# Tensor-engine clock keeping: filler matmuls in idle stretches of the attention and routing pipeline, and wider router products in the shared output bank

A Trainium2 kernel in raw Bass, reviewed for correctness before it was run.

## The reference

~~~python
import numpy as np
import jax
import jax.numpy as jnp
def _softmax(x, axis=-1):
    return jax.nn.softmax(x, axis=axis)
def _gelu(x):
    return jax.nn.gelu(x, approximate=True)
def _silu(x):
    return jax.nn.silu(x)
def _sigmoid(x):
    return jax.nn.sigmoid(x)
def _layernorm(x, axis=-1, eps=1e-05):
    m = jnp.mean(x, axis=axis, keepdims=True)
    v = jnp.var(x, axis=axis, keepdims=True)
    return (x - m) / jnp.sqrt(v + eps)
def _scatter_add(tgt, idx, src, axis=0):
    return tgt.at[idx].add(src)
def _segment_sum(src, seg, n):
    return jax.ops.segment_sum(src, seg, n)
kernel_name = 'mk_seq_preln_d1_jaxref_r8_724a04'
def setup_inputs(seed: int=0):
    np.random.seed(seed)
    _w = jnp.asarray
    def _L0_attn_setup():
        import jax, jax.numpy as jnp
        import numpy as np
        B, S, D, H = (4, 1024, 128, 16)
        HD = D // H
        def elu_feature_map(x):
            return jax.nn.elu(x) + 1.0
        key = jax.random.key(seed)
        k1, k2, k3 = jax.random.split(key, 3)
        x = jax.random.normal(k1, (B, S, D), dtype=jnp.float32)
        w_qkv = jax.random.normal(k2, (3 * D, D), dtype=jnp.float32) * D ** (-0.5)
        w_out = jax.random.normal(k3, (D, D), dtype=jnp.float32) * D ** (-0.5)
        return {'x': x, 'w_qkv': w_qkv, 'w_out': w_out}
    _L0_attn_in = _L0_attn_setup()
    def _L0_ffn_setup():
        import jax, jax.numpy as jnp
        import numpy as np
        import math
        B, S, H, I, E = (4, 256, 128, 512, 8)
        TOP_K = 2
        CAPACITY_FACTOR = 1.25
        key = jax.random.key(seed)
        k1, k2, k3, k4, k5 = jax.random.split(key, 5)
        x = jax.random.normal(k1, (B, S, H), dtype=jnp.float32)
        W_router = jax.random.normal(k2, (E, H), dtype=jnp.float32) * (1.0 / math.sqrt(H))
        b_router = jnp.zeros((E,), dtype=jnp.float32)
        experts_inter = jax.random.normal(k3, (E, H, I), dtype=jnp.float32) * 0.02
        experts_out = jax.random.normal(k4, (E, I, H), dtype=jnp.float32) * 0.02
        return {'x': x, 'W_router': W_router, 'b_router': b_router, 'experts_inter': experts_inter, 'experts_out': experts_out}
    _L0_ffn_in = _L0_ffn_setup()
    _d = {'L0_attn_x': _L0_attn_in['x'], 'L0_attn_w_qkv': _L0_attn_in['w_qkv'], 'L0_attn_w_out': _L0_attn_in['w_out'], 'L0_ffn_W_router': _L0_ffn_in['W_router'], 'L0_ffn_b_router': _L0_ffn_in['b_router'], 'L0_ffn_experts_inter': _L0_ffn_in['experts_inter'], 'L0_ffn_experts_out': _L0_ffn_in['experts_out']}
    _x0 = _d['L0_attn_x']
    _d['L0_attn_x'] = jax.random.normal(jax.random.fold_in(jax.random.key(seed), 1), (8, 1024, 128), dtype=_x0.dtype)
    del _x0
    return _d
def reference(L0_attn_x, L0_attn_w_qkv, L0_attn_w_out, L0_ffn_W_router, L0_ffn_b_router, L0_ffn_experts_inter, L0_ffn_experts_out):
    def _L0_attn_ref(x, w_qkv, w_out):
        import jax, jax.numpy as jnp
        import numpy as np
        B, S, D, H = (4, 1024, 128, 16)
        HD = D // H
        def elu_feature_map(x):
            return jax.nn.elu(x) + 1.0
        Bv, Sv, Dv = x.shape
        qkv = (x @ w_qkv.T).reshape(Bv, Sv, 3, H, HD)
        qkv = jnp.transpose(qkv, (2, 0, 3, 1, 4))
        q, k, v = (qkv[0], qkv[1], qkv[2])
        q = elu_feature_map(q)
        k = elu_feature_map(k)
        kv = jnp.einsum('bhsd,bhse->bhde', k, v)
        out = jnp.einsum('bhsd,bhde->bhse', q, kv)
        k_sum = k.sum(axis=2)
        normalizer = jnp.einsum('bhsd,bhd->bhs', q, k_sum)[..., None]
        normalizer = jnp.maximum(normalizer, 1e-06)
        out = (out / normalizer).transpose(0, 2, 1, 3).reshape(Bv, Sv, Dv)
        return out @ w_out.T
    def _L0_ffn_ref(x, W_router, b_router, experts_inter, experts_out):
        import jax, jax.numpy as jnp
        import numpy as np
        import math
        B, S, H, I, E = (4, 256, 128, 512, 8)
        TOP_K = 2
        CAPACITY_FACTOR = 1.25
        b, s, h = x.shape
        e = experts_inter.shape[0]
        T = b * s
        capacity = math.ceil(T / e * CAPACITY_FACTOR)
        x_flat = x.reshape(T, h)
        logits = x_flat @ W_router.T + b_router
        weights_flat = jax.nn.softmax(logits, axis=-1)
        top_vals, top_idx = jax.lax.top_k(weights_flat, TOP_K)
        topk_flat = jnp.zeros_like(weights_flat).at[jnp.arange(T)[:, None], top_idx].set(top_vals)
        routing_mask = (topk_flat > 0).astype(jnp.int32)
        order = jnp.argsort(-routing_mask, axis=0, stable=True)
        sorted_mask = jnp.take_along_axis(routing_mask, order, axis=0)
        sorted_mask = sorted_mask[:capacity]
        sorted_idx = order[:capacity]
        used_tokens = (sorted_idx * sorted_mask).reshape(-1)
        mask_flat = sorted_mask.reshape(-1).astype(x.dtype)
        inputs_tokens = x_flat[used_tokens] * mask_flat[:, None]
        inputs_tokens = inputs_tokens.reshape(capacity, e, h)
        inputs_weights = jnp.take_along_axis(topk_flat, sorted_idx, axis=0)
        hmid = jnp.einsum('ceh,ehi->cei', inputs_tokens, experts_inter)
        hmid = jax.nn.relu(hmid)
        out = jnp.einsum('cei,eih->ceh', hmid, experts_out)
        out = out * inputs_weights[:, :, None]
        combined = jnp.zeros((T, h), dtype=x.dtype).at[used_tokens].add(out.reshape(-1, h))
        return combined.reshape(b, s, h)
    x = L0_attn_x
    x = x + _L0_attn_ref(_layernorm(x, axis=-1), L0_attn_w_qkv, L0_attn_w_out)
    x = x + _L0_ffn_ref(_layernorm(x, axis=-1), L0_ffn_W_router, L0_ffn_b_router, L0_ffn_experts_inter, L0_ffn_experts_out)
    return x
_drawn_inputs = setup_inputs
def setup_inputs(seed=0):
    import zlib
    import numpy as np
    out = dict(_drawn_inputs(seed))
    spreads = {'L0_ffn_b_router': (0.0, 0.8)}
    factors = {'L0_ffn_experts_inter': 2.682}
    for name, (base, spread) in spreads.items():
        noise = np.random.default_rng([zlib.crc32(name.encode()), seed]).standard_normal(out[name].shape)
        drawn = base * np.exp(spread * noise) if base else spread * noise
        out[name] = jnp.asarray(drawn.astype(out[name].dtype))
    for name, factor in factors.items():
        out[name] = (out[name] * factor).astype(out[name].dtype)
    return out
~~~

## The kernel before

This version passed the check below.

Parts that the change does not touch are left out, as marked.

~~~python
from contextlib import ExitStack
import concourse.bass as bass
from concourse import mybir
F32 = mybir.dt.float32
F32R = mybir.dt.float32r
BF16 = mybir.dt.bfloat16
I32 = mybir.dt.int32
U32 = mybir.dt.uint32
ALU = mybir.AluOpType
ACT = mybir.ActivationFunctionType
AX = mybir.AxisListType
P = 128
HEADS = 16
TOP = 2
LN_EPS = 1e-5
NORM_MIN = 1e-6
ON_QUEUE = 16
HEAD_WARM = (14, 8)
FAR = 16384.0
class Seq:
    def __init__(self, n, parity, half):
        self.n, self.u, self.half = n, parity, half
    @staticmethod
    def fixed(n):
        return Seq(n, n % 2, n // 2)
    def shift(self, k):
        if isinstance(self.n, int):
            return Seq.fixed(self.n + k)
        v = self.u + k
        return Seq(self.n + k, v % 2, self.half + v // 2)
def wait(eng, sem, value, most=None):
    if isinstance(value, int):
        if most is not None:
            value = min(value, most)
        if value <= 0:
            return
    eng.wait_ge(sem, value)
class Chain:
    def __init__(self, eng, sem, per, first=0):
        self.eng, self.sem, self.per, self.first = eng, sem, per, first
    def begin(self, b):
        self.base, self.j = (b.n - self.first) * self.per, 0
    def tick(self, ins):
        self.j += 1
        assert self.j <= self.per
        ins.then_inc(self.sem, 1)
        return self.j
    def after(self, j):
        self.eng.wait_ge(self.sem, self.base + j)
    def link(self, ins):
        self.after(self.tick(ins))
    def end(self):
        assert self.j == self.per, (self.j, self.per)
def moe_layer(nc, x, w_qkv, w_out, w_router, b_router, w_inter, w_exp_out, out):
    NB, S, D = x.shape
    E, _, I = w_inter.shape
    TILES = S // P
    CH = 2
    TC = TILES // CH
    HD = D // HEADS
    CAP = -(-NB * S * 5 // (E * 4))
    ET = CAP // P
    PAIR = 2
    NCH = ET // PAIR
    IB = I // P
    PAY = D + 2 * E
    ROWS = NB * S * TOP
    ON = D + HEADS
    AHEAD = 2
    CHUNKS = E * NCH
    KEPT = 16
    EARLY = 4
    assert D == P and CAP % P == 0 and ET % PAIR == 0 and TC * P == 512
    x_v = x.rearrange("b (p t) d -> b p t d", p=P)
    out_v = out.rearrange("b (p t) d -> b p t d", p=P)
    shares = nc.dram_tensor("shares", [ROWS, D], F32).ap()
    shares_v = shares.rearrange("(b p t) d -> b p (t d)", b=NB, p=P)
    places = nc.dram_tensor("places", [E * CAP, PAY], F32).ap()
    blank_v = places.rearrange("(e p t) c -> e p (t c)", e=E, p=P)
    places_v = places.rearrange("(e m p t) c -> e m p (t c)", e=E, m=NCH, p=P)
    w2_v = w_exp_out.rearrange("e (c p) h -> e p c h", p=P)
    with ExitStack() as ctx:
        def sb(name, shape, dt=F32):
            return ctx.enter_context(nc.sbuf_tensor(name, shape, dt))
        def sem(name):
            return ctx.enter_context(nc.semaphore(name))
        bank = [ctx.enter_context(nc.psum_tensor(f"bank{i}", [P, 512], F32)) for i in range(8)]
        ident = sb("ident", [P, P])
        ident_bf = sb("ident_bf", [P, P], BF16)
        before = sb("before", [P, P], BF16)
        ones_bf = sb("ones_bf", [P, P], BF16)
        head_mask = sb("head_mask", [P, HEADS, HD])
        head_sel = sb("head_sel", [P, HEADS])
        number_e = sb("number_e", [P, TILES, E])
        base_e = sb("base_e", [P, TILES, E])
        bias_e = sb("bias_e", [P, E])
        w_t = sb("w_t", [P, 4, P])
        wr_t = sb("wr_t", [P, E])
        minus_one = sb("minus_one", [P, 1])
        pair_id = sb("pair_id", [P, NB, TILES])
        xs = sb("xs", [P, NB, TILES, PAY])
        stats = sb("stats", [P, AHEAD + NB, 2 * TILES, 6])
        ln = sb("ln", [P, 2, 10, 2 * TILES])
        g_sb = sb("g_sb", [P, D + 1])
        gt_sb = sb("gt_sb", [P, D])
        kvn = sb("kvn", [P, ON])
        nrm = sb("nrm", [P, CH, TC * HEADS])
        rnrm = sb("rnrm", [P, CH, TC * HEADS])
        logit = sb("logit", [P, TILES, E])
        top_val = sb("top_val", [P, TILES, 8])
        top_idx = sb("top_idx", [P, TILES, 8], U32)
        expo = sb("expo", [P, TILES, E])
        total = sb("total", [P, 3, TILES])
        chosen = sb("chosen", [P, TOP, TILES, E])
        either = sb("either", [P, TILES, E])
        taken = sb("taken", [P, E])
        base_m = sb("base_m", [P, TILES, E])
        over = sb("over", [P, TILES, E])
        place = sb("place", [P, TILES, E])
        place_k = sb("place_k", [P, TOP, TILES, E])
        mask_bf = sb("mask_bf", [P, TILES, E], BF16)
        seen = sb("seen", [P, NB + 1, E], BF16)
        choice = sb("choice", [P, TOP, TILES])
        spot = sb("spot", [P, NB, TOP, TILES], I32)
        limit = sb("limit", [P, NCH])
        needs = sb("needs", [P, NCH, E], I32)
        ends = sb("ends", [P, NB - 1], I32)
        rows = sb("rows", [P, E, PAIR, PAY])
        w2 = sb("w2", [P, 2, IB, D])
        row_tokens = sb("row_tokens", [P, KEPT, PAIR], I32)
        with nc.sbuf_tensor("pair_late", [P, NB - EARLY, TILES, TOP, D], F32) as pair_late:
            pass
        w1_hl = [sb(f"w1_{h}", [P, E, I], F32R) for h in ("hi", "lo")]
        w2_hl = [sb(f"w2_{h}", [P, E, IB, D], F32R) for h in ("hi", "lo")]
        with nc.sbuf_tensor("x1t", [P, CH, 512], F32) as x1t:
            pass
        rt_hl = [sb(f"rt_{h}", [P, 2, PAIR * P], F32R) for h in ("hi", "lo")]
        with nc.sbuf_tensor("w_raw", [P, 4, P], F32) as w_raw:
            pass
        with nc.sbuf_tensor("short", [P, NCH, E, NB - 1], F32) as short, \
                nc.sbuf_tensor("late", [P, NCH, E], F32) as late, \
                nc.sbuf_tensor("not_full", [P, NB - 1, E], F32) as not_full, \
                nc.sbuf_tensor("last_chunk", [P, NB - 1, E], F32) as last_chunk, \
                nc.sbuf_tensor("last_of", [P, NB - 1], F32) as last_of:
            pass
        yt = sb("yt", [P, 2, PAIR * P])
        with nc.sbuf_tensor("w1", [P, E, I], F32) as w1:
            pass
        hid_hl = [sb(f"hid_{h}", [P, 2, IB, PAIR * P], F32R) for h in ("hi", "lo")]
        with nc.sbuf_tensor("empty", [P, ET, PAY], F32) as empty, \
                nc.sbuf_tensor("zeros", [P, TILES * TOP * D], F32) as zeros, \
                nc.sbuf_tensor("wr_raw", [E, P], F32) as wr_raw, \
                nc.sbuf_tensor("wr_raw_t", [P, E], F32) as wr_raw_t, \
                nc.sbuf_tensor("ones_f", [P, P], F32) as ones_f, \
                nc.sbuf_tensor("centre", [P, P], F32) as centre:
            pass
        yo = sb("yo", [P, KEPT, PAIR, D])
        with nc.sbuf_tensor("pair_early", [P, EARLY, TILES, TOP, D], F32) as pair_early:
# ... lines 159 to 213 left out
        pair_summed, out_ready, out_stored = sem("pair_summed"), sem("out_ready"), sem("out_stored")
        b_t0, b_t1, b_k, b_q, b_g, b_o0, b_o1, b_y = bank
        o_bank = [b_o0, b_o1]
        def k_bank(s, c):
            return b_o0 if c == 1 and isinstance(s.n, int) and s.n == 0 else b_k
        b_t = [b_t0, b_t1]
        GT0, KV0 = 160, 320
        POS0 = TILES * E
# ... lines 222 to 254 left out
        def _(sp):
# ... lines 256 to 261 left out
            sp.dma_start(wr_raw[:], w_router).then_inc(w_in, ON_QUEUE)
            sp.dma_start(bias_e[:], b_router.rearrange("(a e) -> a e", a=1).to_broadcast([P, E])).then_inc(wr_in, ON_QUEUE)
            load_x(Seq.fixed(1))
            with sp.Fori(1, NB // 2) as i:
# ... lines 266 to 302 left out
        def _(pool):
# ... lines 304 to 324 left out
            g.iota(number_e[:], pattern=[[0, TILES], [1, E]], base=0, channel_multiplier=0,
                   allow_small_or_imprecise_dtypes=True).then_inc(const_done, 1)
            g.iota(base_e[:], pattern=[[0, TILES], [CAP, E]], base=int(FAR), channel_multiplier=0,
                   allow_small_or_imprecise_dtypes=True).then_inc(const_done, 1)
            g.iota(pair_id[:], pattern=[[TOP * S, NB], [TOP, TILES]], base=0, channel_multiplier=TOP * TILES,
                   allow_small_or_imprecise_dtypes=True).then_inc(payload_ids, 1)
            g.iota(limit[:], pattern=[[PAIR * P, NCH]], base=PAIR * P, channel_multiplier=0,
                   allow_small_or_imprecise_dtypes=True).then_inc(limits_set, 1)
            def arrived(b):
                pool.wait_ge(sent[b], TILES * TOP * ON_QUEUE)
# ... lines 335 to 406 left out
        def _(pe):
            mm, turn = nc.tensor.matmul, nc.tensor.transpose
            pe.wait_ge(const_done, 8)
            pe.wait_ge(w_in, 3 * ON_QUEUE)
            for c in range(4):
                turn(b_t0[:, c * P:(c + 1) * P], w_raw[:, c, :], ident[:])
            turn(b_t1[:, 0:E], wr_raw[:], ident[0:E, 0:E]).then_inc(w_turned, 1)
            def plus_one(b_out):
                mm(b_out[:].rearrange("p (k n) -> p k n", n=P), ones_bf[0:1, :],
                   ones_bf[0:1, :].rearrange("p (a n) -> p a n", a=1).to_broadcast([1, TC, P]), start=True, stop=False)
            def turn_x(s, c):
                pe.wait_ge(xn_ready, s.n * CH + (c + 1))
                wait(pe, x1t_ready[c], s.n - 1)
                for k in range(TC):
                    ins = turn(b_t[c][:, k * P:(k + 1) * P], xn[:, s.u, c * TC + k, 0:D], ident[:])
                ins.then_inc(x_turned[c], 1)
            def make_k(s, c):
                pe.wait_ge(xt_ready[c], s.n + 1)
                b = k_bank(s, c)
                if b is b_k:
                    wait(pe, phik_ready, s.n * CH + c)
                plus_one(b)
                for k in range(TC):
                    ins = mm(b[:, k * P:(k + 1) * P], xt[:, c, k * P:(k + 1) * P], w_t[:, 1, :],
                             start=False, stop=(k == TC - 1))
                ins.then_inc(k_made, 1)
            def make_q(s, c):
                pe.wait_ge(xt_ready[c], s.n + 1)
                wait(pe, phiq_ready, s.n * CH + c)
                plus_one(b_q)
                mm(b_q[:], w_t[:, 0, :], xt[:, c, :], start=False, stop=True).then_inc(q_made, 1)
            def make_g(s, c):
                pe.wait_ge(phik_ready, s.n * CH + (c + 1))
                if c == 0:
                    wait(pe, kvn_ready, s.n)
                for k in range(TC):
                    ins = mm(b_g[:, 0:D + 1], phik[:, c, k * P:(k + 1) * P], xn[:, s.u, c * TC + k, :],
                             start=(c == 0 and k == 0), stop=(c == 1 and k == TC - 1))
                ins.then_inc(g_made if c else g_half, 1)
            def turn_g(s):
                pe.wait_ge(g_kept, s.n + 1)
                turn(b_g[:, GT0:GT0 + P], g_sb[:, 0:D], ident[:]).then_inc(g_turned, 1)
            def make_kv(s):
                pe.wait_ge(gt_kept, s.n + 1)
                mm(b_g[:, KV0:KV0 + P], gt_sb[:], w_t[:, 2, :], start=True, stop=True).then_inc(kv_made, 1)
            def make_o(s, c):
                if c == 0:
                    pe.wait_ge(kvn_ready, s.n + 1)
                pe.wait_ge(phiq_ready, s.n * CH + (c + 1))
                wait(pe, o_ready, s.n * CH + c)
                for k in range(TC):
                    ins = mm(o_bank[k // 2][:, (k % 2) * 256:(k % 2) * 256 + ON],
                             phiqt[:, s.u, c, k * P:(k + 1) * P], kvn[:], start=True, stop=True)
                ins.then_inc(o_made, 1)
            def turn_o(s, c):
                pe.wait_ge(o_ready, s.n * CH + (c + 1))
                wait(pe, xt_ready[c], s.n + 2, NB)
                wait(pe, x1t_ready[c], s.n)
                for k in range(TC):
                    ins = turn(b_t[c][:, k * P:(k + 1) * P], on[:, c, k * P:(k + 1) * P], ident[:])
                ins.then_inc(o_turned[c], 1)
            def make_y(s, c):
                pe.wait_ge(ot_ready[c], s.n + 1)
                if c == 0:
                    wait(pe, places_read, s.n)
                else:
                    pe.wait_ge(x1_ready, s.n * CH + 1)
                for k in range(TC):
                    ins = mm(b_y[:, k * P:(k + 1) * P], ot[:, c, k * P:(k + 1) * P], w_t[:, 3, :],
                             start=True, stop=True)
                ins.then_inc(y_made, 1)
            def turn_x1(s, c):
                pe.wait_ge(x1_ready, s.n * CH + (c + 1))
                wait(pe, ot_ready[c], s.n + 1)
                for k in range(TC):
                    ins = turn(b_t[c][:, k * P:(k + 1) * P], xs[:, s.n, c * TC + k, 0:D], ident[:])
                ins.then_inc(x1_turned[c], 1)
            def route(s, c):
                pe.wait_ge(x1t_ready[c], s.n + 1)
                if c == 0:
                    pe.wait_ge(x1_ready, s.n * CH + CH)
                    pe.wait_ge(wr_centred, 1)
                for k in range(TC):
                    j = c * TC + k
                    ins = mm(b_y[:, j * E:(j + 1) * E], x1t[:, c, k * P:(k + 1) * P], wr_t[:],
                             start=True, stop=True)
                if c == 1:
                    ins.then_inc(logits_made, 1)
            def positions(s):
                pe.wait_ge(mask_ready, s.n + 1)
                pos = b_y[:, POS0:2 * POS0].rearrange("p (t e) -> p t e", e=E)
                mm(pos, ones_bf[:], seen[:, s.n:s.n + 1, :].to_broadcast([P, TILES, E]),
                   start=True, stop=False)
                for j in range(TILES):
                    m = mask_bf[:, j:j + 1, :]
                    if j < TILES - 1:
                        mm(pos[:, j + 1:, :], ident_bf[:], m.to_broadcast([P, TILES - 1 - j, E]),
                           start=False, stop=False)
                    ins = mm(pos, before[:], m.to_broadcast([P, TILES, E]), start=False, stop=(j == TILES - 1))
                ins.then_inc(pos_made, 1)
            def centre_w1(e):
                if e == 0:
                    pe.wait_ge(w1_in, E * ON_QUEUE)
                    pe.wait_ge(centre_set, 1)
                    pe.wait_ge(phik_ready, NB * CH)
                elif e == 1:
                    pe.wait_ge(phiq_ready, NB * CH)
                wait(pe, w1_lo_ready, e - 1)
                mm(w1_bank(e)[:], centre[:], w1[:, e, :], start=True, stop=True).then_inc(w1_centred, 1)
            def count():
                pe.wait_ge(spots_ready, NB - 1)
                mm(b_g[:, 0:(NB - 1) * E], ones_bf[:], seen[:, 1:NB, :].rearrange("p b e -> p (b e)"),
                   start=True, stop=True).then_inc(counts_made, 1)
            def head():
                a, b = Seq.fixed(0), Seq.fixed(1)
                turn_x(a, 0)
                turn_x(a, 1)
                make_k(a, 0)
                make_k(a, 1)
                make_q(a, 0)
                make_g(a, 0)
                make_q(a, 1)
                make_g(a, 1)
                turn_x(b, 0)
                turn_g(a)
                turn_x(b, 1)
                make_kv(a)
                make_o(a, 0)
                make_k(b, 0)
                make_o(a, 1)
                turn_o(a, 0)
                make_y(a, 0)
                make_k(b, 1)
                turn_o(a, 1)
                make_y(a, 1)
                turn_x1(a, 0)
                make_q(b, 0)
                turn_x1(a, 1)
                route(a, 0)
                route(a, 1)
                make_g(b, 0)
                make_q(b, 1)
                make_g(b, 1)
                positions(a)
            def step(do, t):
                if t == NB + 1:
                    count()
                do(turn_g, 1)
                do(turn_x1, 2, 1, first=1)
                do(route, 2, 0, first=1)
                if t == NB + 1:
                    centre_w1(7)
                do(make_kv, 1)
                do(route, 2, 1, first=1)
                do(make_o, 1, 0)
                if t == NB:
                    centre_w1(0)
                do(turn_x, 0, 0)
                do(make_k, 0, 0)
                do(make_o, 1, 1)
                if t == NB:
                    centre_w1(1)
                do(turn_x, 0, 1)
                do(turn_o, 1, 0)
                do(positions, 2, first=1)
                if t == NB:
                    centre_w1(2)
                    centre_w1(3)
                do(make_q, 0, 0)
                do(make_k, 0, 1)
                do(make_y, 1, 0)
                do(turn_o, 1, 1)
                if t == NB:
                    centre_w1(4)
                do(make_g, 0, 0)
                do(make_y, 1, 1)
                if t == NB:
                    centre_w1(5)
                do(make_q, 0, 1)
                do(make_g, 0, 1)
                do(turn_x1, 1, 0)
                if t == NB:
                    centre_w1(6)
            for k in range(HEAD_WARM[0]):
                turn(b_o1[:, 0:P], ident[:], ident[:])
            pe.wait_ge(w_kept, 1)
            mm(b_y[:, 0:E], ones_f[:], wr_raw_t[:], start=True, stop=True).then_inc(wr_summed, 1)
            for k in range(HEAD_WARM[1]):
                turn(b_o1[:, 0:P], ident[:], ident[:])
            head()
            run(pe, step, 2, NB + 1, (NB + 2, NB + 2))
            def products(out, weights, moving):
                terms = [(w[a], x[b]) for w, x in zip(weights, moving) for a, b in ((0, 0), (0, 1), (1, 0))]
                for j, (w, x) in enumerate(terms):
                    ins = mm(out, w, x, start=(j == 0), stop=(j == len(terms) - 1))
                return ins
            def turn_rows(c):
                e, v = c % E, c % 2
                pe.wait_ge(rows_in[e], (c // E + 1) * ON_QUEUE)
                wait(pe, rt_lo_ready, c - 1)
                for k in range(PAIR):
                    ins = turn(bank[v][:, k * P:(k + 1) * P], rows[:, e, k, 0:D], ident[:])
                ins.then_inc(r_turned, 1)
            def hidden(c):
                e, v = c % E, c % 2
                if c == 0:
                    pe.wait_ge(w1_lo_ready, E)
                if c == 1:
                    pe.wait_ge(needs_set, 1)
                pe.wait_ge(rt_lo_ready, c + 1)
                for i in range(IB):
                    ins = products(bank[2 + 2 * v + i // 2][:, (i % 2) * 256:(i % 2) * 256 + PAIR * P],
                                   [[w[:, e, i * P:(i + 1) * P] for w in w1_hl]], [[r[:, v, :] for r in rt_hl]])
                    if i % 2:
                        ins.then_inc(h_made, 1)
            def expert_out(c):
                e, v = c % E, c % 2
                if c == 0:
                    pe.wait_ge(w2_lo_ready, E)
                if c == 1:
                    pe.wait_ge(places_read, NB)
                pe.wait_ge(h_lo_ready, c * 2 + 2)
                wait(pe, yo_ready, c - 1)
                products(bank[6 + v][:, 0:PAIR * P],
                         [[w[:, e, i, :] for w in w2_hl] for i in range(IB)],
                         [[h[:, v, i, :] for h in hid_hl] for i in range(IB)]).then_inc(e_made, 1)
            def turn_y(c):
                v = c % 2
                pe.wait_ge(yt_ready, c + 1)
                for k in range(PAIR):
                    ins = turn(bank[6 + v][:, 256 + k * P:256 + (k + 1) * P], yt[:, v, k * P:(k + 1) * P], ident[:])
                ins.then_inc(y_turned, 1)
            walk(turn_rows, hidden, expert_out, turn_y)
        @block.scalar
        def _(act):
            f = nc.scalar.activation
            def first_norm(s, c):
                if c == 0:
                    act.wait_ge(ln_ready, s.n + 1)
                    wait(act, g_made, s.n - 1)
                elif isinstance(s.n, int) and s.n == 0:
                    act.wait_ge(half_normed, 1)
                    act.sem_inc(xn_ready, 1)
                    return
                for j in range(c * TC, (c + 1) * TC):
                    ins = f(xn[:, s.u, j, 0:D], xs[:, s.n, j, 0:D], ACT.Identity,
                            bias=ln[:, s.u, 9, TILES + j:TILES + j + 1], scale=ln[:, s.u, 8, TILES + j:TILES + j + 1])
                ins.then_inc(xn_ready, 1)
            def keep_xt(s, c):
                act.wait_ge(x_turned[c], s.n + 1)
                wait(act, q_made, (s.n - 1) * CH + (c + 1))
                nc.scalar.copy(xt[:, c, :], b_t[c][:]).then_inc(xt_ready[c], 1)
            def exp_k(s, c):
                act.wait_ge(k_made, s.n * CH + (c + 1))
                wait(act, phik_ready, (s.n - 1) * CH + (c + 1))
                f(kx[:, c, :], k_bank(s, c)[:], ACT.Exp, bias=minus_one[:]).then_inc(k_exp, 1)
            def exp_q(s, c):
                act.wait_ge(q_made, s.n * CH + (c + 1))
                wait(act, phiq_ready, (s.n - 1) * CH + (c + 1))
                f(qx[:, c, :], b_q[:], ACT.Exp, bias=minus_one[:]).then_inc(q_exp, 1)
            def keep_g(s):
                act.wait_ge(g_made, s.n + 1)
                wait(act, kvn_ready, s.n)
                nc.scalar.copy(g_sb[:], b_g[:, 0:D + 1]).then_inc(g_kept, 1)
            def keep_gt(s):
                act.wait_ge(g_turned, s.n + 1)
                nc.scalar.copy(gt_sb[:], b_g[:, GT0:GT0 + P]).then_inc(gt_kept, 1)
            def keep_ot(s, c):
                act.wait_ge(o_turned[c], s.n + 1)
                wait(act, y_made, (s.n - 1) * CH + (c + 1))
                nc.scalar.copy(ot[:, c, :], b_t[c][:]).then_inc(ot_ready[c], 1)
            def rough_root(s):
# ... lines 679 to 682 left out
            def keep_x1t(s, c):
                act.wait_ge(x1_turned[c], s.n + 1)
                wait(act, logits_made, s.n)
                nc.scalar.copy(x1t[:, c, :], b_t[c][:]).then_inc(x1t_ready[c], 1)
            def exp_logits(s):
                wait(act, mask_ready, s.n)
# ... lines 689 to 788 left out
        def _(dve):
# ... lines 790 to 831 left out
                ch.link(v.scalar_tensor_tensor(out=r[:, 8, :], in0=r[:, 7, :], scalar=1.5, in1=r[:, 6, :],
                                               op0=ALU.add, op1=ALU.mult))
                ch.end()
                v.scalar_tensor_tensor(out=r[:, 9, :], in0=r[:, 0, :], scalar=-0.5, in1=r[:, 8, :],
                                       op0=ALU.mult, op1=ALU.mult).then_inc(ln_ready, 1)
            def phi_k(s, c):
                dve.wait_ge(k_exp, s.n * CH + (c + 1))
                wait(dve, g_made if c else g_half, s.n)
                v.scalar_tensor_tensor(out=phik[:, c, :], in0=k_bank(s, c)[:], scalar=1.0, in1=kx[:, c, :],
                                       op0=ALU.max, op1=ALU.min).then_inc(phik_ready, 1)
            def phi_q(s, c):
                dve.wait_ge(q_exp, s.n * CH + (c + 1))
                wait(dve, o_made, (s.n - 1) * CH)
                v.scalar_tensor_tensor(out=phiqt[:, s.u, c, :], in0=b_q[:], scalar=1.0, in1=qx[:, c, :],
                                       op0=ALU.max, op1=ALU.min).then_inc(phiq_ready, 1)
            def mask_kv(s):
                dve.wait_ge(kv_made, s.n + 1)
                wait(dve, o_made, s.n * CH)
                v.tensor_tensor(kvn[:, 0:D], b_g[:, KV0:KV0 + P], head_mask[:].rearrange("p h j -> p (h j)"),
                                ALU.mult)
                v.tensor_scalar(kvn[:, D:ON], head_sel[:], g_sb[:, D:D + 1], None, ALU.mult).then_inc(kvn_ready, 1)
            def normalise_o(s, c):
                dve.wait_ge(o_made, s.n * CH + (c + 1))
                wait(dve, o_turned[c], s.n)
                ch = o_links
                if c == 0:
                    ch.begin(s)
                else:
                    ch.base, ch.j = s.n * ch.per, ch.per // 2
                def heads(h):
                    return slice(h * 2 * HEADS, (h + 1) * 2 * HEADS)
                floored = [ch.tick(v.tensor_scalar(
                    nrm[:, c, heads(h)].rearrange("p (k n) -> p k n", k=2),
                    o_bank[h][:].rearrange("p (k n) -> p k n", n=256)[:, :, D:ON], NORM_MIN, None, ALU.max))
                    for h in range(2)]
                inverse = []
                for h in range(2):
                    ch.after(floored[h])
                    inverse.append(ch.tick(v.reciprocal(rnrm[:, c, heads(h)], nrm[:, c, heads(h)])))
                for h in range(2):
                    ch.after(inverse[h])
                    src = o_bank[h][:].rearrange("p (k n) -> p k n", n=256)[:, :, 0:D]
                    r = rnrm[:, c, heads(h)].rearrange("p (k h a) -> p k h a", k=2, a=1)
                    ins = v.tensor_tensor(
                        on[:, c, h * 256:(h + 1) * 256].rearrange("p (k h j) -> p k h j", k=2, j=HD),
                        src.rearrange("p k (h j) -> p k h j", j=HD), r.to_broadcast([P, 2, HEADS, HD]), ALU.mult)
                ins.then_inc(o_ready, 1)
            def residual(s, c):
                dve.wait_ge(y_made, s.n * CH + (c + 1))
                half = xs[:, s.n, c * TC:(c + 1) * TC, 0:D]
                v.tensor_tensor(half, b_y[:].rearrange("p (t d) -> p t d", d=D), half, ALU.add).then_inc(x1_ready, 1)
                dve.wait_ge(x1_ready, s.n * CH + (c + 1))
                for k in range(TC):
                    ins = v.bn_stats(stats[:, s.n + AHEAD, c * TC + k, :], half[:, k, :])
                if c == CH - 1:
                    ins.then_inc(stats2_ready, 1)
            def bcast_e(m):
                return m[:].rearrange("p (a e) -> p a e", a=1).to_broadcast([P, TILES, E])
            def wide(m):
                return m.rearrange("p (t a) -> p t a", a=1).to_broadcast([P, TILES, E])
            def choose(s):
                dve.wait_ge(logits_made, s.n + 1)
                dve.wait_ge(ln_ready, s.n + (AHEAD + 1))
                ch = choose_links
                ch.begin(s)
                v.tensor_tensor(logit[:], b_y[:, 0:TILES * E].rearrange("p (t e) -> p t e", e=E),
                                wide(ln[:, s.u, 8, 0:TILES]), ALU.mult).then_inc(logits_kept, 1)
                dve.wait_ge(logits_kept, s.n + 1)
                ch.link(v.tensor_tensor(logit[:], logit[:], bcast_e(bias_e), ALU.add))
                for k in range(TILES):
                    ins = v.max(top_val[:, k, :], logit[:, k, :])
                ch.link(ins)
                v.tensor_tensor(expo[:], logit[:], top_val[:, :, 0:1].to_broadcast([P, TILES, E]),
                                ALU.subtract).then_inc(shifted, 1)
                for k in range(TILES):
                    ins = v.max_index(top_idx[:, k, :], top_val[:, k, :], logit[:, k, :])
                ch.link(ins)
                ch.link(v.tensor_tensor(
                    chosen[:], number_e[:].rearrange("p (a t) e -> p a t e", a=1).to_broadcast([P, TOP, TILES, E]),
                    top_idx[:, :, 0:TOP].rearrange("p t (k a) -> p k t a", a=1).to_broadcast([P, TOP, TILES, E]),
                    ALU.is_equal))
                ch.end()
                v.tensor_tensor(either[:], chosen[:, 0], chosen[:, 1], ALU.add)
            def weigh(s):
                dve.wait_ge(exps, s.n + 1)
                weight, number = xs[:, s.n, :, D:D + E], xs[:, s.n, :, D + E:PAY].bitcast(I32)
                ch = weigh_links
                ch.begin(s)
                summed = ch.tick(v.tensor_reduce(total[:, 0, :], expo[:], AX.X, ALU.add))
                v.tensor_tensor(number, chosen[:, 1], wide(pair_id[:, s.n, :]), ALU.add)
                ch.after(summed)
                ch.link(v.reciprocal(total[:, 1, :], total[:, 0, :]))
                ch.link(v.tensor_tensor(total[:, 2, :], total[:, 1, :], ln[:, s.u, 8, 0:TILES], ALU.mult))
                v.tensor_tensor(weight, expo[:], wide(total[:, 2, :]), ALU.mult)
                wait(dve, pos_made, s.n)
                v.scalar_tensor_tensor(out=mask_bf[:], in0=expo[:], scalar=0.0, in1=either[:],
                                       op0=ALU.is_gt, op1=ALU.mult).then_inc(mask_ready, 1)
                dve.wait_ge(mask_ready, s.n + 1)
                ch.link(v.scalar_tensor_tensor(out=base_m[:], in0=mask_bf[:], scalar=-FAR, in1=base_e[:],
                                               op0=ALU.mult, op1=ALU.add))
                ch.end()
            def find_places(s):
                dve.wait_ge(pos_made, s.n + 1)
                ch = place_links
                ch.begin(s)
                pos = b_y[:, POS0:2 * POS0].rearrange("p (t e) -> p t e", e=E)
                ch.tick(v.tensor_scalar(over[:], pos, float(CAP), FAR, ALU.is_ge, ALU.mult))
                v.tensor_tensor(place[:], pos, base_m[:], ALU.add).then_inc(places_read, 1)
                dve.wait_ge(places_read, s.n + 1)
                moved = ch.tick(v.tensor_tensor(place[:], place[:], over[:], ALU.add))
                v.tensor_reduce(taken[:], mask_bf[:].rearrange("p t e -> p e t"), AX.X, ALU.add)
                ch.after(moved)
                ch.link(v.tensor_tensor(
                    place_k[:].rearrange("p k t e -> p k (t e)"), chosen[:].rearrange("p k t e -> p k (t e)"),
                    place[:].rearrange("p (a t) e -> p a (t e)", a=1).to_broadcast([P, TOP, TILES * E]), ALU.mult))
                v.tensor_tensor(seen[:, s.n + 1], seen[:, s.n], taken[:], ALU.add)
                ch.link(v.tensor_reduce(choice[:], place_k[:], AX.X, ALU.add))
                ch.end()
                v.tensor_copy(spot[:, s.n], choice[:]).then_inc(spots_ready, 1)
            def keep_weights():
                dve.wait_ge(w_turned, 1)
                v.tensor_copy(w_t[:].rearrange("p c d -> p (c d)"), b_t0[:])
                v.tensor_copy(wr_raw_t[:], b_t1[:, 0:E])
                dve.wait_ge(const_done, 8)
                v.tensor_copy(ident_bf[:], ident[:]).then_inc(w_kept, 1)
                v.tensor_scalar(centre[:], ident[:], -1.0 / D, None, ALU.add).then_inc(centre_set, 1)
            def half_norm():
                dve.wait_ge(ln_ready, 1)
                for j in range(TC, TILES):
                    ins = v.tensor_scalar(xn[:, 0, j, 0:D], xs[:, 0, j, 0:D], ln[:, 0, 8, TILES + j:TILES + j + 1],
                                          ln[:, 0, 9, TILES + j:TILES + j + 1], ALU.mult, ALU.add)
                ins.then_inc(half_normed, 1)
            def centre_router():
                dve.wait_ge(wr_in, ON_QUEUE)
                dve.wait_ge(payload_ids, 1)
                dve.wait_ge(wr_summed, 1)
                v.scalar_tensor_tensor(out=wr_t[:], in0=b_y[:, 0:E], scalar=-1.0 / D, in1=wr_raw_t[:],
                                       op0=ALU.mult, op1=ALU.add).then_inc(wr_centred, 1)
            def head():
# ... lines 971 to 1010 left out
            def find_needs():
                dve.wait_ge(limits_set, 1)
                dve.wait_ge(counts_made, 1)
                v.tensor_tensor(
                    short[:], b_g[:, 0:(NB - 1) * E].rearrange("p (a b e) -> p a e b", a=1, e=E).to_broadcast([P, NCH, E, NB - 1]),
                    limit[:].rearrange("p (m a b) -> p m a b", a=1, b=1).to_broadcast([P, NCH, E, NB - 1]),
                    ALU.is_lt).then_inc(needs_chain, 1)
                dve.wait_ge(needs_chain, 1)
# ... lines 1019 to 1109 left out
_INS = ["L0_attn_x", "L0_attn_w_qkv", "L0_attn_w_out", "L0_ffn_W_router", "L0_ffn_b_router",
        "L0_ffn_experts_inter", "L0_ffn_experts_out"]
_OUTS = [((8, 1024, 128), "float32")]
def kernel(**inputs):
# ... lines 1114 to 1119 left out
    for name in _INS:
        a = _np.ascontiguousarray(inputs[name])
        arrays[f"in_{name}_dram"] = a
        args.append(nc.dram_tensor(f"in_{name}_dram", a.shape, _mybir.dt.from_np(a.dtype), kind="ExternalInput").ap())
    for i, (shape, dtype) in enumerate(_OUTS):
        dt = _mybir.dt.from_np(_np.dtype(dtype))
        args.append(nc.dram_tensor(f"out_{i}_dram", shape, dt, kind="ExternalOutput").ap())
# ... lines 1127 to 1131 left out
~~~

## The change

The change aims to keep the tensor engine busy through stretches where it waits on other engines, so that its clock is not throttled back. A helper, `keep_clock`, issues full-bank bf16 identity products into a PSUM bank that holds nothing live at that moment. It is called in the head, in chosen steps and before the first expert chunk. The router product is also repeated four times across its moving operand, and the reader of the logits takes only the first copy of each tile.

~~~diff
--- before.py
+++ after.py
@@ -69,8 +69,10 @@
     AHEAD = 2
     CHUNKS = E * NCH
     KEPT = 16
     EARLY = 4
+    WIDE = 4
+    COLD = (2,)
     assert D == P and CAP % P == 0 and ET % PAIR == 0 and TC * P == 512
     x_v = x.rearrange("b (p t) d -> b p t d", p=P)
     out_v = out.rearrange("b (p t) d -> b p t d", p=P)
     shares = nc.dram_tensor("shares", [ROWS, D], F32).ap()
@@ -487,9 +489,11 @@
                     pe.wait_ge(x1_ready, s.n * CH + CH)
                     pe.wait_ge(wr_centred, 1)
                 for k in range(TC):
                     j = c * TC + k
-                    ins = mm(b_y[:, j * E:(j + 1) * E], x1t[:, c, k * P:(k + 1) * P], wr_t[:],
+                    ins = mm(b_y[:, j * WIDE * E:(j + 1) * WIDE * E].rearrange("p (a e) -> p a e", e=E),
+                             x1t[:, c, k * P:(k + 1) * P],
+                             wr_t[:].rearrange("p (a e) -> p a e", a=1).to_broadcast([P, WIDE, E]),
                              start=True, stop=True)
                 if c == 1:
                     ins.then_inc(logits_made, 1)
             def positions(s):
@@ -516,8 +520,12 @@
             def count():
                 pe.wait_ge(spots_ready, NB - 1)
                 mm(b_g[:, 0:(NB - 1) * E], ones_bf[:], seen[:, 1:NB, :].rearrange("p b e -> p (b e)"),
                    start=True, stop=True).then_inc(counts_made, 1)
+            def keep_clock(n, free):
+                for k in range(n):
+                    mm(free[:].rearrange("p (a n) -> p a n", n=P), ident_bf[:],
+                       ident_bf[:].rearrange("p (a n) -> p a n", a=1).to_broadcast([P, TC, P]), start=True, stop=True)
             def head():
                 a, b = Seq.fixed(0), Seq.fixed(1)
                 turn_x(a, 0)
                 turn_x(a, 1)
@@ -527,8 +535,9 @@
                 make_g(a, 0)
                 make_q(a, 1)
                 make_g(a, 1)
                 turn_x(b, 0)
+                keep_clock(6, b_o1)
                 turn_g(a)
                 turn_x(b, 1)
                 make_kv(a)
                 make_o(a, 0)
@@ -546,8 +555,9 @@
                 route(a, 1)
                 make_g(b, 0)
                 make_q(b, 1)
                 make_g(b, 1)
+                keep_clock(4, b_o1)
                 positions(a)
             def step(do, t):
                 if t == NB + 1:
                     count()
@@ -557,21 +567,28 @@
                 if t == NB + 1:
                     centre_w1(7)
                 do(make_kv, 1)
                 do(route, 2, 1, first=1)
+                if t in COLD:
+                    keep_clock(6, b_o1)
                 do(make_o, 1, 0)
                 if t == NB:
                     centre_w1(0)
                 do(turn_x, 0, 0)
                 do(make_k, 0, 0)
+                if t == NB:
+                    keep_clock(5, b_t1)
                 do(make_o, 1, 1)
                 if t == NB:
                     centre_w1(1)
                 do(turn_x, 0, 1)
                 do(turn_o, 1, 0)
+                if t == NB + 1:
+                    keep_clock(10, b_o1)
                 do(positions, 2, first=1)
                 if t == NB:
                     centre_w1(2)
+                    keep_clock(5, b_t1)
                     centre_w1(3)
                 do(make_q, 0, 0)
                 do(make_k, 0, 1)
                 do(make_y, 1, 0)
@@ -609,8 +626,9 @@
                 ins.then_inc(r_turned, 1)
             def hidden(c):
                 e, v = c % E, c % 2
                 if c == 0:
+                    keep_clock(8, b_o1)
                     pe.wait_ge(w1_lo_ready, E)
                 if c == 1:
                     pe.wait_ge(needs_set, 1)
                 pe.wait_ge(rt_lo_ready, c + 1)
@@ -893,9 +911,9 @@
                 dve.wait_ge(logits_made, s.n + 1)
                 dve.wait_ge(ln_ready, s.n + (AHEAD + 1))
                 ch = choose_links
                 ch.begin(s)
-                v.tensor_tensor(logit[:], b_y[:, 0:TILES * E].rearrange("p (t e) -> p t e", e=E),
+                v.tensor_tensor(logit[:], b_y[:, 0:TILES * WIDE * E].rearrange("p (t e) -> p t e", e=WIDE * E)[:, :, 0:E],
                                 wide(ln[:, s.u, 8, 0:TILES]), ALU.mult).then_inc(logits_kept, 1)
                 dve.wait_ge(logits_kept, s.n + 1)
                 ch.link(v.tensor_tensor(logit[:], logit[:], bcast_e(bias_e), ALU.add))
                 for k in range(TILES):
~~~

## The check

The check is the build for the chip, then a run in the instruction-level simulator with its race detector on. The run must end, and the outputs must be finite and agree with the reference within bounds. The ways it can end:

A. it passes
B. a data race: two accesses to the same memory (SBUF, PSUM or DRAM) that nothing orders, a PSUM bank conflict among them
C. a semaphore race: a wait that different increments can meet, or an increment or clear that is not ordered with a wait and can change what the wait sees
D. deadlock or hang: instructions wait on each other for ever, whether the build finds the cycle, the simulator stops, or the run times out
E. NaN or inf turns up in an output or on the way
F. wrong values: finite, but they differ from the reference by more than the check allows
G. a read of memory that was never written or still holds another tile's data, or an access out of bounds
H. the build refuses the kernel: no space, an operand or instruction that the hardware rules do not allow, or a check of the builder such as low-precision accumulation
I. the chip stops the program with an error

## The review, before the run

The filler matmuls carry no waits and no semaphores. Each one is safe only if its bank's last reader has already been waited for on the PE queue and the next real use is a later PE write.

**Fillers into `b_o1` (bank 6).**
- Head, first call (6): only the warm-up `turn(b_o1[:, 0:P], ...)` has touched the bank. `k_bank` borrows `b_o0`, not `b_o1`. `make_o(a, 0)` comes later with `start=True`. Safe.
- Head, second call (4): the last reader is `normalise_o(a, 1)`. Its final `tensor_tensor` reads bank 6 and increments `o_ready`. `turn_o(a, 1)` already waited for `o_ready` at 2. The floor read of that bank is ordered earlier by `ch.after(floored[h])`. Safe.
- `t in COLD` (t = 2): no `make_o` lies between the previous filler and this one, and `make_o(1, 0)` follows. `t` is already compared with `==` to integers, so `in` adds nothing new. Safe.
- t = NB+1 (10): `make_o(7, 1)` was read by `normalise_o(7, 1)`. `turn_o(7, 1)` in step NB waited for `o_ready` at 16. Safe.
- `hidden(0)` (8): bank 6 is next written by `expert_out(0)`, later on the same queue. `hidden` itself uses banks 2 to 5. Safe.

**Fillers into `b_t1` at t = NB.**
- The last writer is `turn_x1(6, 1)` and its reader is `keep_x1t(6, 1)`. `route(6, 1)`, earlier in the same step, waits for `x1t_ready[1]` at 7.
- `turn_x` has no sequence 8 to run. Between the two fillers PE transposes only into `b_t0`. `turn_o(7, 1)` then rewrites all 512 columns. Safe.

**`w1_bank`.** Its body is not shown. `centre_w1(0)` waits for `phik_ready`, `centre_w1(1)` for `phiq_ready`, and later ones for `w1_lo_ready` at e-1. That fits two alternating banks, `b_k` and `b_q`. `hidden(0)`, which uses banks 2 and 3, waits for `w1_lo_ready` at E, which agrees. Neither `b_t1` nor `b_o1` fits those waits.

**Filler operands.** `ident_bf` is covered by `pe.wait_ge(w_kept, 1)` before the head. The output is [128, 4, 128] and the moving operand is broadcast to [P, TC, P] with TC = 4. This is the same form as `plus_one`, and it fills exactly one 2 KiB bank.

**Wider router product; this deserves the least trust.**
- The logits used to fill columns 0–63, beside positions at 64–127. With WIDE·E = 32 columns per tile they fill 0–255, so tiles 2 and 3 now overlap the position columns.
- Logits of s against positions of s: `choose` reads the logits and increments `logits_kept`. DVE waits on that and only later increments `mask_ready`, for which `positions(s)` waits. The logits are consumed first.
- Positions of s-1 against route of s: `make_y(s, 0)` waits for `places_read` at s before rewriting the whole bank, and `route(s, 0)` follows it.
- Route against y: `route(s, 0)` waits for `x1_ready` at s·CH+CH, so both residual halves have been read.
- Accumulation bits: as the Trainium skill's PSUM page says, a first matmul clears written-bits over the whole bank on the quadrants it writes, but not data. Each route product is a complete group. `positions` opens with one `start=True` matmul over all 64 of its columns, so stale logits are overwritten, not added.
- Reader: `rearrange("p (t e) -> p t e", e=WIDE * E)[:, :, 0:E]` gives [P, 8, 8] starting at column 32t. That matches `j * WIDE * E`. Every column it reads has been written.

**Semaphore counts.** None changed: `logits_made` still fires once, on route half 1. No wait was added, so no new deadlock cycle exists.

**Numerics.** The replicated columns hold the same fp32 product. Filler outputs are finite and never read. A summation change in the simulator could flip a near-tie in top-2 only with very small probability.

**Build.** The fp32 matmul with a stride-0 moving dimension is the only new operand form. bf16 broadcasts of this kind already pass, and nothing in the pages forbids it for fp32.

Chances: A 91%, B 3%, C 0.5%, D 0.5%, E 0.5%, F 2%, G 0.5%, H 1.5%, I 0.5%.

Forecast: A

## The result

The version passed the check. It also gave the right result on a Trainium2 chip.

## An earlier try

An earlier version of this change failed with a data race:

~~~text
PsumBankConflict: PSUM bank conflict (core 0): DVE READ(bank6) and the earlier PE WRITE(bank6) both use PSUM bank 6, partitions 0-31, and nothing orders them: the earlier instruction is PE instruction #749 and engine DVE is only synchronized with PE instructions through #728. Two engines may not access one 2048-byte PSUM bank within the same 32-partition quadrant at the same time, reads included and whether or not their bytes overlap (here partitions 0-127 on PE and 0-127 on DVE): the bank is one single-ported RAM per partition and the hardware does not arbitrate. On trn2 the NEFF runs to completion and NRT reports TRAINIUM_NC_ERROR_TYPE_PSUM_COLLISION (NRT_EXEC_COMPLETED_WITH_ERR, code 1004), a colliding read can return corrupted data and a colliding Activation or DVE write is mostly dropped; measured for every pairing of a PE write, an Activation read or write and a DVE read or write in one block, clean across quadrants and across banks. Order the two with a semaphore wait, or put them on different banks. (neuron-cc's scheduler fences such pairs, in a pass concourse does not run; Tile serializes the accesses to each PSUM bank.)
[cut]
~~~

From that version to this one:

~~~diff
--- before.py
+++ after.py
@@ -515,33 +515,34 @@
                     pe.wait_ge(phik_ready, NB * CH)
                 elif e == 1:
                     pe.wait_ge(phiq_ready, NB * CH)
                 wait(pe, w1_lo_ready, e - 1)
                 mm(w1_bank(e)[:], centre[:], w1[:, e, :], start=True, stop=True).then_inc(w1_centred, 1)
             def count():
                 pe.wait_ge(spots_ready, NB - 1)
                 mm(b_g[:, 0:(NB - 1) * E], ones_bf[:], seen[:, 1:NB, :].rearrange("p b e -> p (b e)"),
                    start=True, stop=True).then_inc(counts_made, 1)
-            def keep_clock(n):
+            def keep_clock(n, free):
                 for k in range(n):
-                    mm(b_o1[:, ON:256], ident_bf[:], ident_bf[:, 0:256 - ON], start=True, stop=True)
+                    mm(free[:].rearrange("p (a n) -> p a n", n=P), ident_bf[:],
+                       ident_bf[:].rearrange("p (a n) -> p a n", a=1).to_broadcast([P, TC, P]), start=True, stop=True)
             def head():
                 a, b = Seq.fixed(0), Seq.fixed(1)
                 turn_x(a, 0)
                 turn_x(a, 1)
                 make_k(a, 0)
                 make_k(a, 1)
                 make_q(a, 0)
                 make_g(a, 0)
                 make_q(a, 1)
                 make_g(a, 1)
                 turn_x(b, 0)
-                keep_clock(24)
+                keep_clock(6, b_o1)
                 turn_g(a)
                 turn_x(b, 1)
                 make_kv(a)
                 make_o(a, 0)
                 make_k(b, 0)
                 make_o(a, 1)
                 turn_o(a, 0)
                 make_y(a, 0)
                 make_k(b, 1)
@@ -549,50 +550,50 @@
                 make_y(a, 1)
                 turn_x1(a, 0)
                 make_q(b, 0)
                 turn_x1(a, 1)
                 route(a, 0)
                 route(a, 1)
                 make_g(b, 0)
                 make_q(b, 1)
                 make_g(b, 1)
-                keep_clock(16)
+                keep_clock(4, b_o1)
                 positions(a)
             def step(do, t):
                 if t == NB + 1:
                     count()
                 do(turn_g, 1)
                 do(turn_x1, 2, 1, first=1)
                 do(route, 2, 0, first=1)
                 if t == NB + 1:
                     centre_w1(7)
                 do(make_kv, 1)
                 do(route, 2, 1, first=1)
                 if t in COLD:
-                    keep_clock(24)
+                    keep_clock(6, b_o1)
                 do(make_o, 1, 0)
                 if t == NB:
                     centre_w1(0)
                 do(turn_x, 0, 0)
                 do(make_k, 0, 0)
                 if t == NB:
-                    keep_clock(20)
+                    keep_clock(5, b_t1)
                 do(make_o, 1, 1)
                 if t == NB:
                     centre_w1(1)
                 do(turn_x, 0, 1)
                 do(turn_o, 1, 0)
                 if t == NB + 1:
-                    keep_clock(40)
+                    keep_clock(10, b_o1)
                 do(positions, 2, first=1)
                 if t == NB:
                     centre_w1(2)
-                    keep_clock(20)
+                    keep_clock(5, b_t1)
                     centre_w1(3)
                 do(make_q, 0, 0)
                 do(make_k, 0, 1)
                 do(make_y, 1, 0)
                 do(turn_o, 1, 1)
                 if t == NB:
                     centre_w1(4)
                 do(make_g, 0, 0)
                 do(make_y, 1, 1)
@@ -620,19 +621,19 @@
                 e, v = c % E, c % 2
                 pe.wait_ge(rows_in[e], (c // E + 1) * ON_QUEUE)
                 wait(pe, rt_lo_ready, c - 1)
                 for k in range(PAIR):
                     ins = turn(bank[v][:, k * P:(k + 1) * P], rows[:, e, k, 0:D], ident[:])
                 ins.then_inc(r_turned, 1)
             def hidden(c):
                 e, v = c % E, c % 2
                 if c == 0:
-                    keep_clock(30)
+                    keep_clock(8, b_o1)
                     pe.wait_ge(w1_lo_ready, E)
                 if c == 1:
                     pe.wait_ge(needs_set, 1)
                 pe.wait_ge(rt_lo_ready, c + 1)
                 for i in range(IB):
                     ins = products(bank[2 + 2 * v + i // 2][:, (i % 2) * 256:(i % 2) * 256 + PAIR * P],
                                    [[w[:, e, i * P:(i + 1) * P] for w in w1_hl]], [[r[:, v, :] for r in rt_hl]])
                     if i % 2:
                         ins.then_inc(h_made, 1)
~~~

## Which parts matter

Each of these was run through the same check:

- the change without its part at lines 531 to 550 (from `turn_g(a)`) of the kernel before: passed the check

## Why

The fillers from `keep_clock` have no wait and no increment. Each, except the first in the head, whose bank no printed reader has touched yet, relies on a wait already passed on the tensor engine's queue that proves the bank's last reader finished.

**The two fillers at `t == NB`.** These are the riskiest. In that step `make_o(7, 0)` writes both output banks, because `o_bank[k // 2]` runs over k = 0..3. `normalise_o(7, 0)` then reads both. The next tensor-engine wait for that read is `wait(pe, o_ready, s.n * CH + c)` in `make_o(7, 1)`, which follows the first filler.

The earlier try put that filler in `b_o1[:, ON:256]`, columns `make_o` never uses. It failed with a vector-engine read of bank 6 against a tensor-engine write of bank 6. The message says overlap of bytes is irrelevant.

The numbers fit this site. After the last matmul of `make_o(7, 0)`, up to and including the last filler, come one `centre_w1(0)` matmul and 20 fillers. That makes 21, and 749 − 728 = 21, if waits carry no number. The vector instruction itself is not printed.

The second `t == NB` filler had no covering `o_ready` wait either. `turn_o(7, 0)` waits only for `o_ready` at 15, while `normalise_o(7, 1)` raises it to 16. `positions(6)` and `centre_w1(2)` also wait before that filler, but the lines that would show whether those waits follow the read are left out. Moving only the first filler was not run.

**Why `b_t1` is free there.** Its last content is `turn_x1(6, 1)`, read by `keep_x1t(6, 1)`. `route(6, 1)`, earlier in step 8, passes `pe.wait_ge(x1t_ready[c], s.n + 1)`, that is 7. There is no sequence 8, so `turn_x` does not run. `turn_o(7, 1)` later rewrites all 512 columns.

**The fillers left in `b_o1`.**
- Before the first head filler, the printed code touches the bank only in the warm-up transposes.
- The second head filler and the one at `t in COLD` follow `turn_o(a, 1)`, which waited for `o_ready` at 2. No `make_o` lies between.
- At `t == NB + 1`, `turn_o(7, 1)` in step 8 has waited for 16.
- In `hidden(0)`, the same wait for 16 still covers the last reader, and bank 6 is next written by `expert_out(0)`, later on the same queue.

The run without the two head fillers also passed, so nothing depends on them for correctness.

**The wider router product.** Eight tiles of 32 columns fill columns 0–255 of `b_y`, so tiles 2 and 3 now cover the positions' columns 64–127. The order needed was already present, because the bank rule ignores columns.
- `choose(s)` reads the logits and waits on `logits_kept`. `mask_ready` comes later, and `positions(s)` waits for it.
- `make_y(s, 0)` waits for `places_read` at s before it replaces the positions of s − 1. `route(s, 0)` follows it.
- The first matmul of `positions` has `start=True` over all 64 columns, so old logits are overwritten rather than added to.

The reader's `e=WIDE * E` and the writer's `j * WIDE * E` use one stride. Keeping the old slice `0:TILES * E` would have handed tiles 0 to 3 four copies of tile 0's logits, which are finite but wrong (not run).

**Not settled.** The body of `w1_bank` is left out. The pass says only that no conflict was found with it. No timing is shown, so whether the fillers keep the clock up is open.

## On a chip

This version gave the right result on a Trainium2 chip, so nothing about its correctness on that run stays open. A simulator pass does not show whether the fillers hold the tensor engine at its higher clock. The Trainium skill's page on the tensor engine describes that gate, but no timing is shown here.

## The review in hindsight

The forecast was right. The deciding step was to name, for each filler, the last reader of its bank and the tensor-engine wait that covers it. At `hidden(0)` the review named only the next writer. For the `t == NB` fillers that wait was `route(6, 1)` on `x1t_ready[1]` at 7, together with the absence of any `turn_x` for a sequence 8. The work on columns 64–127 of `b_y` was also right.

One gap is real but small. The review showed that `b_t1` is free at `t == NB` without asking why those two calls differ from the rest. Placing `make_o(7, 0)`, the filler and the `o_ready` wait of `make_o(7, 1)` in code order would have shown that `b_o1` may still be being read there. The earlier try failed with a conflict on that bank. The claim that `w1_bank` alternates `b_k` and `b_q` was an inference from waits, and it was presented as one.

## What to carry to other kernels

When filler matmuls without waits are added, find for each call site the bank's last access by another engine and the wait, earlier on the tensor engine's queue, that covers it, and check that the bank holds nothing still to be read. One bank need not be free at every site. Unused columns give no protection: a tensor-engine write and a vector-engine read in the same bank and quadrant conflict, if nothing orders them, even when their bytes are disjoint. When a product grows inside a shared bank, check that the earlier tenant has been read before it is overwritten, that the later tenant starts with an overwriting matmul and that the reader's stride changed with the writer's.
